# A change to a kernel

A Trainium2 kernel in raw Bass. Each change is traced through the code before it is run; then its result is given, and at the end why.

## The inputs

From the reference program:

~~~python
kernel_name = 'mk_conv_attn_hybrid_d2_conv_nchw256_r2_5fb6e2'
~~~

The reference program's inputs, by name, type and shape:

~~~text
x: float32 [8, 128, 32, 32]
L0_conv_bn_gamma: float32 [128]
L0_conv_bn_beta: float32 [128]
L0_conv_bn_mean: float32 [128]
L0_conv_bn_var: float32 [128]
L0_conv_dw_w: float32 [128]
L0_conv_pw_w: float32 [384, 128]
L0_conv_out_w: float32 [128, 128]
L0_conv_out_b: float32 [128]
L1_attn_w_qkv: float32 [384, 128]
L1_attn_w_proj: float32 [128, 128]
L1_attn_qn_w: float32 [2]
L1_attn_kn_w: float32 [2]
L1_ffn_Wr: float32 [128, 8]
L1_ffn_br: float32 [8]
L1_ffn_W1: float32 [8, 128, 128]
L1_ffn_b1: float32 [8, 128]
L1_ffn_g1: float32 [8, 128]
L1_ffn_be1: float32 [8, 128]
L1_ffn_m1: float32 [8, 128]
L1_ffn_v1: float32 [8, 128]
L1_ffn_W2: float32 [8, 128, 128]
L1_ffn_b2: float32 [8, 128]
L1_ffn_g2: float32 [8, 128]
L1_ffn_be2: float32 [8, 128]
L1_ffn_m2: float32 [8, 128]
L1_ffn_v2: float32 [8, 128]
L1_ffn_Wo: float32 [8, 128, 128]
L1_ffn_bo: float32 [8, 128]
~~~

## The kernel

This version passes the check below. Parts that the changes do not touch are left out, as marked.

~~~python
from contextlib import ExitStack
import concourse.bass as bass
from concourse import mybir
F32 = mybir.dt.float32
BF16 = mybir.dt.bfloat16
ACT = mybir.ActivationFunctionType
ALU = mybir.AluOpType
AX_X = mybir.AxisListType.X
ds = bass.ds
P = 128
B = 8
H = W = 32
T = H * W
HALF = T // 2
NT = T // P
NH0 = 4
D0 = P // NH0
NH1 = P // 2
NHB = B * NH1
# ... lines 20 to 28 left out
GUARD = 60.0
BIG = 3.0e38
INC = 16
QS = 256
STEPS = T // QS
SUB = 8
TURN = 2 * STEPS * SUB
GK = W
RB = P // GK
L_MOVE = NH0
L_EXP = 9
L_SUM = 10
L_NORM = 23
L_PV = 24
L_OUT = L_PV + SUB
TAIL = L_OUT
STACK = 12
QROWS, KROWS = STACK + 3, STACK
# ... lines 47 to 68 left out
def hybrid_kernel(nc, a, out):
# ... lines 70 to 73 left out
    qstack = nc.dram_tensor("qstack", (QROWS, NHB, T), BF16, kind="Internal").ap()
    kstack = nc.dram_tensor("kstack", (KROWS, NHB, T), BF16, kind="Internal").ap()
    attn1 = nc.dram_tensor("attn1", (NHB, 3, T), F32, kind="Internal").ap()
    with ExitStack() as ctx:
        def sb(name, shape, dt=F32):
            return ctx.enter_context(nc.sbuf_tensor(name, shape, dt))
        def sem(name):
            return ctx.enter_context(nc.semaphore(name))
        X = sb("X", [P, B, T])
        WT = sb("WT", [P, 8 * P])
        ident = sb("ident", [P, P])
        mean_w = sb("mean_w", [P, P])
# ... lines 86 to 88 left out
        qkw = sb("qkw", [P, 4])
# ... lines 90 to 92 left out
        eps_c = sb("eps_c", [P, 5])
        Yall = sb("Yall", [P, B, T])
# ... lines 95 to 116 left out
        cut = Cut()
        WR = cut([8, P])
        PRr = cut([P])
        cut = Cut(8 * 1024)
        xbn = [cut([T]) for _ in range(2)]
        parts = [cut([6, T], BF16) for _ in range(2)]
        rest0 = [cut([T]) for _ in range(2)]
        v_out = [cut([T]) for _ in range(2)]
        cut = Cut()
        E0 = [cut([NT, NH0, QS]) for _ in range(2)]
# ... lines 127 to 131 left out
        rec = cut([QS])
        rec_rest = cut([QS])
        rec_parts = cut([3, QS], BF16)
        maxima = cut([2 * NH0, GK], BF16)
        spread = cut([NT, P], BF16)
        window = cut([2 * GK - RB])
        identb = cut([P], BF16)
        cut = Cut()
        V1 = cut([NT, NHB * 3])
# ... lines 141 to 153 stand in the diff
        PR1 = [cut([CW]) for _ in range(PRING)]
        Vg = [cut([NT, VW]) for _ in range(2)]
        Oe = [Yall[:, 0, :], Yall[:, 1, :]]
        cut = Cut()
        exc = [cut([T]) for _ in range(2)]
        esq = [cut([T]) for _ in range(2)]
# ... lines 160 to 164 left out
        cut = Cut(cut.at)
# ... lines 166 to 177 left out
        def bank(k, n=1):
            return ps[:, k * HALF:(k + n) * HALF]
        c_scale0, c_bias0, c_wq, c_ck, c_t = 0, 1, 2, 4, 6
        c_A1, c_B1, c_A2, c_B2, c_sd = 8, 16, 24, 32, 40
        def cv(c, n=1):
            return CV[:, c:c + n]
        def param(name):
            if name in PARAMS:
                k = NE * PARAMS.index(name)
                return PT[:, k:k + NE]
            k = NE * len(PARAMS) + VECTORS.index(name)
            return PT[:, k:k + 1]
        def wt(what):
            k, n = {"q0": (0, P), "k0": (P, P), "v0": (2 * P, P), "out": (3 * P, P),
                    "qk1": (4 * P, 2 * P), "v1": (6 * P, P), "proj": (7 * P, P)}[what]
            return WT[:, k:k + n]
        w_loaded, ffn_w_loaded = sem("w_loaded"), sem("ffn_w_loaded")
        x_loaded_first, x_loaded_rest = sem("x_loaded_first"), sem("x_loaded_rest")
        ident_set, eps_set = sem("ident_set"), sem("eps_set")
        w_turned, w_copied = sem("w_turned"), sem("w_copied")
        param_step, param_sd = sem("param_step"), sem("param_sd")
        a_bn, a_mm, a_hi, a_rest, a_lo = [sem(n) for n in ("a_bn", "a_mm", "a_hi", "a_rest", "a_lo")]
        a_stored = [sem("a_stored_even"), sem("a_stored_odd")]
        k_loaded = [sem("k_loaded_even"), sem("k_loaded_odd")]
        v_loaded = [sem("v_loaded_even"), sem("v_loaded_odd")]
        q_loaded = [sem("q_loaded_low"), sem("q_loaded_high")]
        b_const = sem("b_constants")
        b_raw, b_max, b_moved, b_guard = [sem(n) for n in ("b_raw_scores", "b_max", "b_max_turned", "b_guard")]
        b_qk, b_exp, b_sum, b_summed = [sem(n) for n in ("b_scores", "b_exp", "b_sum", "b_sum_copied")]
        b_rec, b_rhi, b_rrest, b_rmid, b_rlo = [sem(n) for n in (
            "b_rec", "b_rec_hi", "b_rec_rest", "b_rec_mid", "b_rec_lo")]
# ... lines 209 to 215 stand in the diff
        d_loaded = [sem("d_loaded_even"), sem("d_loaded_odd")]
        d_qk, d_exp, d_mask, d_pv = [sem(n) for n in ("d_scores", "d_exp", "d_mask", "d_pv")]
        d_v, d_ev = sem("d_values"), sem("d_copied_out")
        d_stored = [sem("d_stored_even"), sem("d_stored_odd")]
        f_mm, f_dve, f_exp, f_set = [sem(n) for n in ("f_mm", "f_dve", "f_exp", "f_set")]
        f_wbps, f_wbA, f_wbV = sem("f_wb_product"), sem("f_wb_copied_act"), sem("f_wb_copied_dve")
        g_h1, g_r1, g_h2, g_r2 = [sem(n) for n in ("g_h1", "g_relu1", "g_h2", "g_relu2")]
        g_w, g_y3, g_y, g_res = [sem(n) for n in ("g_weighted", "g_third", "g_sum", "g_res")]
        out_stored = [sem("out_stored_low"), sem("out_stored_high")]
# ... lines 225 to 229 left out
        C_STORES = 13
        MASKS = [2 * sum(j == t for j, t in ch) for ch in CHUNKS]
        def wait(eng, s, v):
            if isinstance(v, int) and v <= 0:
                return
            eng.wait_ge(s, v)
        def peeled(eng, n, body):
            body(0)
            with eng.Fori(1, n) as i:
                body(i)
# ... lines 240 to 244 left out
        def in_range(i, k, lag):
            if not isinstance(i, int):
                return True
            return 0 <= i * TURN + k - lag < B // 2 * TURN
        def wait_moved(eng, i, st):
            if isinstance(i, int) and i * 2 * STEPS + st < 0:
                return
            eng.wait_ge(rs_loaded[st % 2], i * (STEPS * RS_LOADS * INC) + (st // 2 + 1) * (RS_LOADS * INC))
        class Steps:
            def __init__(self, s, names):
# ... lines 255 to 278 stand in the diff
            return ap[:, th * HALF:(th + 1) * HALF]
        def flat(ap):
            return ap.rearrange("p n t -> p (n t)")
        block = ctx.enter_context(nc.Block())
        @block.sync
        def _(sp):
            sp.dma_start(X[:, 0:2, :], x_v[:, 0:2, :]).then_inc(x_loaded_first, INC)
# ... lines 286 to 294 left out
            for k, name in enumerate(["L1_attn_qn_w", "L1_attn_kn_w"]):
                sp.dma_start(qkw[:, 2 * k:2 * k + 2],
                             a[name].rearrange("(o c) -> o c", o=1).to_broadcast([P, 2])).then_inc(w_loaded, INC)
# ... lines 298 to 317 left out
            def load_q(b, th):
                for tile, kinds in ((Q1, (0, 0, 1)), (Q2, (0, 2, 1))):
                    for r, kind in reversed(list(enumerate(kinds))):
                        src = parts0[ds(b, 1), kind, :, th * HALF:(th + 1) * HALF]\
                            .rearrange("o (n i) t -> i (o n) t", n=NH0)
                        sp.dma_start(tile[th][D0 * r:D0 * (r + 1), :, :], src).then_inc(q_loaded[th], INC)
            def load_v(b, par):
                sp.dma_start(V0[par], values0[ds(b, 1)].rearrange("o p t -> p (o t)")).then_inc(v_loaded[par], INC)
# ... lines 326 to 333 stand in the diff
                    par, q = st // STEPS, st % STEPS
                    b, sub = i * 2 + par, i * TURN + par * (TURN // 2)
                    if not (last and par == 1) and q in (1, 2):
                        sp.wait_ge(b_qk, sub * 2 + 2 * SUB * (STEPS // 2) * q)
                        load_q(b + 1, q - 1)
                    if not last and q == 3:
                        sp.wait_ge(b_qk, sub * 2 + TURN)
# ... lines 341 to 348 left out
            load_v(0, 0)
            load_k(1, 1)
            load_v(1, 1)
            feed(0)
            with sp.Fori(1, B // 2 - 1) as i:
                feed(i)
# ... lines 355 to 376 stand in the diff
                sp.dma_start(Ks[par][0:KROWS, :, :], kstack[:, ds(g * HG, HG), :]).then_inc(d_loaded[par], INC)
            def store_group(g, par):
                sp.wait_ge(d_ev, g * 2 + 2)
                for j in range(HG):
                    sp.dma_start(attn1[ds(g * HG + j, 1)].rearrange("o r t -> (o r) t"),
                                 Oe[par][32 * j:32 * j + 3, :]).then_inc(d_stored[par], INC)
# ... lines 383 to 413 left out
        def _(pool):
# ... lines 415 to 447 left out
            with pool.Fori(0, B // 2) as i:
                for par in range(2):
                    b = i * 2 + par
                    for k in range(2):
                        pool.wait_ge(a_hi, b * 5 + 4 + k)
                        pool.tensor_tensor(parts[par][:, 3 * k + 2, :], rest0[k], parts[par][:, 3 * k + 1, :],
                                           ALU.subtract).then_inc(a_lo, 1)
            def pool_b(i):
                for par in range(2):
                    g = i * 2 + par
                    pool.wait_ge(b_rmid, g + 1)
                    if par:
                        pool.wait_ge(rs_loaded[0], i * (RS_LOADS * INC) + RS_LOADS * INC)
                    else:
                        wait(pool, rs_loaded[1], i * (RS_LOADS * INC))
                    pool.tensor_tensor(rec_parts[:, 2, :], rec_rest, rec_parts[:, 1, :], ALU.subtract).then_inc(b_rlo, 1)
            peeled(pool, NSTEP // 2, pool_b)
            pool.wait_ge(b_out, NSTEP)
# ... lines 466 to 493 stand in the diff
            def pool_d(i):
                for par in range(2):
                    g = i * 2 + par
                    wait(pool, d_pv, g * NC - NC)
                    group_values(g, par)
            peeled(pool, NG // 2, pool_d)
# ... lines 500 to 503 left out
            for par in range(2):
                e_v = expand[:, par, :].rearrange("p (h d) -> p h d", d=2)
                pool.affine_select(out=e_v, in_=e_v, compare_op=ALU.not_equal, fill=1.0, base=-NH1 * par,
                                   pattern=[[-1, NH1], [0, 2]], channel_multiplier=1).then_inc(e_set, 1)
# ... lines 508 to 517 left out
        def _(act):
# ... lines 519 to 543 left out
            def act_b(i, subs):
                for k in subs:
                    K = i * TURN + k
# ... lines 547 to 559 left out
                    if k % SUB == 3 and in_range(i, k, L_SUM + SUB + 1):
                        st = (k - L_SUM - SUB - 1) // SUB
                        act.wait_ge(b_rec, i * (2 * STEPS) + st + 1)
                        wait_moved(act, i, st - 1)
                        act.activation(rec_parts[:, 0, :], rec, ACT.Copy).then_inc(b_rhi, 1)
                    if k % SUB == 4 and in_range(i, k, L_SUM + SUB + 2):
                        g = i * (2 * STEPS) + (k - L_SUM - SUB - 2) // SUB
                        act.wait_ge(b_rrest, g + 1)
                        act.activation(rec_parts[:, 1, :], rec_rest, ACT.Copy).then_inc(b_rmid, 1)
                    if in_range(i, k, L_EXP):
                        c = (k - L_EXP) % TURN
                        for hp in range(2):
                            act.wait_ge(b_qk, K * 2 + (hp + 1 - 2 * L_EXP))
                            wait(act, b_pv, K + (1 - L_EXP - 2 * SUB))
                            act.activation(E0[c // SUB % 2][:, c % SUB, 2 * hp:2 * hp + 2, :].rearrange("p n q -> p (n q)"),
                                           bank(2 + hp), ACT.Exp, scale=SCALE0).then_inc(b_exp, 1)
                    if k % SUB == L_OUT % SUB and in_range(i, k, L_OUT):
                        g0 = (k - L_OUT) // SUB
                        act.wait_ge(b_pv, i * TURN + (g0 + 1) * SUB)
                        act.activation(Yall[:, ds(i * 2 + g0 // STEPS, 1), (g0 % STEPS) * QS:(g0 % STEPS + 1) * QS]
                                       .rearrange("p o t -> p (o t)"), bank(6)[:, 0:QS], ACT.Copy).then_inc(b_out, 1)
# ... lines 581 to 615 stand in the diff
                for par in range(2):
                    for c in range(NC):
                        k = i * (2 * NC) + (par * NC + c)
                        s = (par * NC + c) % 2
                        act.wait_ge(d_qk, k + 1)
                        wait(act, d_pv, k - (PRING - 1))
                        act.activation(PR1[(par * NC + c) % PRING], bank(UPC * s, UPC), ACT.Exp).then_inc(d_exp, 1)
            peeled(act, NG // 2, act_d)
            with act.Fori(0, B // 2) as i:
                for par in range(2):
                    ED.after(act, i, f"xc{par}")
                    act.activation(esq[par], exc[par], ACT.Square).then_inc(e_act, 1)
                for par in range(2):
                    EP.after(act, i, f"var{par}")
                    act.activation(esq[par], bank(2 * par, 2), ACT.Sqrt, bias=eps_c[:, 0:1]).then_inc(e_act, 1)
# ... lines 631 to 635 left out
            def act_f(i):
                def relu2(k):
# ... lines 638 to 640 left out
                    act.activation(h2[k % 2], bank(2 + k % 2), ACT.Relu, bias=cv(c_B2 + e),
                                   scale=cv(c_A2 + e)).then_inc(g_r2, 1)
                for k in range(2 * NE):
# ... lines 644 to 646 left out
                    act.activation(h1[k % 2], bank(k % 2), ACT.Relu, bias=cv(c_B1 + e),
                                   scale=cv(c_A1 + e)).then_inc(g_r1, 1)
# ... lines 649 to 653 left out
        def _(pe):
# ... lines 655 to 661 left out
            def pe_a(i):
                for par in range(2):
                    b = i * 2 + par
                    pe.wait_ge(a_bn, b + 1)
                    for k, w in enumerate(("q0", "k0")):
                        wait(pe, a_rest, b * 2 + (k - 1))
# ... lines 668 to 670 left out
                    wait(pe, a_hi, b * 5 - 2)
                    for t in range(NT):
                        mm = pe.matmul(bank(4, 2)[:, t * P:(t + 1) * P], xbn[par][:, t * P:(t + 1) * P], wt("v0"),
                                       start=True, stop=True)
                    mm.then_inc(a_mm, 1)
            peeled(pe, B // 2, pe_a)
# ... lines 677 to 682 stand in the diff
                    if k % NH0 == 0 and in_range(i, k, L_MOVE):
                        pe.wait_ge(b_max, K)
                        wait(pe, b_guard, i * (TURN // NH0) + (k // NH0 - 1))
                        wait(pe, b_exp, K * 2 + (-1 - 2 * L_EXP))
                        for n in range(NH0):
                            mm = pe.matmul(bank(2)[3 * GK:P, n * P:(n + 1) * P],
                                           maxima[:, (k + n - L_MOVE) % SUB, :], identb, start=True, stop=True)
                        mm.then_inc(b_moved, 1)
                    if in_range(i, k, 0):
                        par, q, qb, n = k // (TURN // 2), k // SUB % STEPS, k // NH0 % 2, k % NH0
                        if k % (TURN // 2) == 0:
                            pe.wait_ge(k_loaded[par], i * (K_LOADS * INC) + K_LOADS * INC)
                        if q % 2 == 0 and k % SUB == 0:
                            pe.wait_ge(q_loaded[q // 2], (i * 2 + (par + 1)) * (Q_LOADS * INC))
                        wait(pe, b_max, K)
                        at = (q % 2) * QS + qb * P
                        for th in range(2):
# ... lines 700 to 705 stand in the diff
                            par, q, kb = c // (TURN // 2), c // SUB % STEPS, c % SUB
                            at = (q % 2) * QS
                            if k % NH0 == 0 and hp == 0 and in_range(i, k, L_MOVE):
                                wait(pe, b_guard, i * (TURN // NH0) + k // NH0)
                            if kb == 0 and hp == 0:
                                pe.wait_ge(b_guard, (i * (TURN // SUB) + ((k - L_EXP) // SUB + 1)) * (SUB // NH0))
                            wait(pe, b_exp, K * 2 + (hp - 1 - 2 * L_EXP))
# ... lines 713 to 718 left out
                            mm.then_inc(b_qk, 1)
                        if in_range(i, k, L_NORM):
                            c = (k - L_NORM) % TURN
                            if c % SUB == 0 and hp == 0:
                                wait_moved(pe, i, (k - L_NORM) // SUB)
                            wait(pe, b_norm, K * 2 + (hp - 1 - 2 * L_NORM))
# ... lines 725 to 741 stand in the diff
                        if c % (TURN // 2) == 0:
                            pe.wait_ge(v_loaded[par], (i + (k - L_PV) // TURN) * INC + INC)
                        if kb == 0:
                            wait(pe, b_out, i * (2 * STEPS) + (k - L_PV) // SUB)
                        pe.wait_ge(b_norm, K * 2 + (2 - 2 * L_PV))
                        for n in range(NH0):
                            v = kb * P + D0 * n
                            mm = pe.matmul(bank(6)[D0 * n:D0 * (n + 1), 0:QS], V0[par][:, v:v + D0], E0[sl][:, kb, n, :],
                                           start=kb == 0, stop=kb == SUB - 1, skip_group_check=True)
# ... lines 751 to 793 stand in the diff
                wait(pe, d_exp, i * (2 * NC) + (par * NC + c - 1))
                at = UPC * ((par * NC + c) % 2)
                for h in range(HG - 1):
                    for s, j, t, n in runs(CHUNKS[c], False):
                        pe.matmul(bank(at + h)[:, s * P:(s + n) * P], Ks[par][:, h, j * P:(j + 1) * P],
                                  Qs[par][:, h, t * P:(t + n) * P], start=True, stop=True)
# ... lines 800 to 850 left out
            def pe_e(i):
                def image(ap, par, th):
                    return ap[:, ds(i * 2 + par, 1), th * HALF:(th + 1) * HALF].rearrange("p o t -> p (o t)")
# ... lines 854 to 927 left out
        def _(dve):
# ... lines 929 to 936 left out
            def chain(ins):
                step[0] += 1
                ins.then_inc(param_step, 1)
                dve.wait_ge(param_step, step[0])
# ... lines 941 to 943 left out
            for c_A, c_B, k in ((c_A1, c_B1, "1"), (c_A2, c_B2, "2")):
# ... lines 945 to 947 left out
                chain(dve.tensor_tensor(cv(c_B, NE), cv(c_B, NE), cv(c_A, NE), ALU.mult))
                chain(dve.tensor_tensor(cv(c_B, NE), cv(c_B, NE), param("L1_ffn_be" + k), ALU.add))
            chain(dve.tensor_tensor(cv(c_scale0), param("L0_conv_bn_gamma"), cv(c_sd + 2 * NE), ALU.mult))
            chain(dve.tensor_tensor(cv(c_scale0), cv(c_scale0), param("L0_conv_dw_w"), ALU.mult))
            chain(dve.tensor_tensor(cv(c_bias0), param("L0_conv_bn_beta"), param("L0_conv_dw_w"), ALU.mult))
            chain(dve.tensor_tensor(cv(c_t), param("L0_conv_bn_mean"), cv(c_scale0), ALU.mult))
# ... lines 954 to 960 stand in the diff
                    wait(dve, a_mm, b * 3 - 3)
                    dve.tensor_scalar(xbn[par], X[:, ds(b, 1), :].rearrange("p o t -> p (o t)"), cv(c_scale0),
                                      cv(c_bias0), ALU.mult, ALU.add).then_inc(a_bn, 1)
                    for k in range(2):
                        dve.wait_ge(a_hi, b * 5 + (k + 1))
                        wait(dve, a_lo, b * 2 + (k - 1))
                        dve.tensor_tensor(rest0[k], bank(2 * k, 2), parts[par][:, 3 * k, :],
                                          ALU.subtract).then_inc(a_rest, 1)
# ... lines 969 to 973 left out
            def dve_b(i, subs):
                for k in subs:
                    K = i * TURN + k
                    if in_range(i, k, 0):
                        dve.wait_ge(b_raw, K + 1)
# ... lines 979 to 981 left out
                    if in_range(i, k, L_NORM):
                        c = (k - L_NORM) % TURN
                        for hp in range(2):
                            e = E0[c // SUB % 2][:, c % SUB, 2 * hp:2 * hp + 2, :].rearrange("p n q -> p (n q)")
                            dve.wait_ge(b_spread, K * 2 + (hp + 1 - 2 * L_NORM))
                            dve.tensor_tensor(e, e, bank(4 + hp), ALU.mult).then_inc(b_norm, 1)
                    if k % SUB == 2 and in_range(i, k, L_SUM + SUB):
                        g = i * (2 * STEPS) + (k - L_SUM - SUB) // SUB
                        dve.wait_ge(b_summed, g + 1)
                        wait(dve, b_rrest, g)
                        dve.reciprocal(rec, sums).then_inc(b_rec, 1)
                    if k % SUB == 3 and in_range(i, k, L_SUM + SUB + 1):
                        g = i * (2 * STEPS) + (k - L_SUM - SUB - 1) // SUB
                        dve.wait_ge(b_rhi, g + 1)
                        wait(dve, b_rlo, g)
                        dve.tensor_tensor(rec_rest, rec, rec_parts[:, 0, :], ALU.subtract).then_inc(b_rrest, 1)
            turns(dve, dve_b)
# ... lines 999 to 1053 stand in the diff
                    wait(dve, d_stored[par], i * (HG * INC))
                    dve.wait_ge(d_pv, g * NC + (CHUNK_A + 1))
                else:
                    dve.wait_ge(d_pv, g * NC + NC)
                dve.tensor_copy(half(Oe[par], hh), bank(6 + hh)).then_inc(d_ev, 1)
            def dve_d(i):
# ... lines 1060 to 1081 left out
            def dve_e(i):
# ... lines 1083 to 1088 left out
                for par in range(2):
                    xi = X[:, ds(i * 2 + par, 1), :].rearrange("p o t -> p (o t)")
                    EP.after(dve, i, f"z{par}")
                    dve.tensor_tensor(xi, xi, bank(2 * par, 2), ALU.add).then_inc(e_dve, 1)
                for par in range(2):
                    xi = X[:, ds(i * 2 + par, 1), :].rearrange("p o t -> p (o t)")
# ... lines 1095 to 1167 left out
~~~

## The check

Each version is built for the chip and then run in the instruction-level simulator with its race detector on. The run must end, and the outputs must be finite and agree with the reference within bounds. A version can fail by a data race, a semaphore race, a deadlock, NaN or inf, wrong values, a read of memory that it has not written, or a refusal by the build. The simulator fills memory that was never written with NaN and refuses most reads of bytes that still belong to an earlier tile.

## Change 1, to the kernel above

~~~diff
--- before.py
+++ after.py
@@ -141,13 +141,12 @@
         in_c = cut.at
         xc = [cut([T]) for _ in range(2)]
         sq = [cut([T]) for _ in range(2)]
-        xn = [cut([T]) for _ in range(2)]
         ss = [cut([HALF]) for _ in range(2)]
         sqa = [cut([HALF]) for _ in range(2)]
         nrm = [cut([HALF]) for _ in range(5)]
         rst = [cut([HALF]) for _ in range(5)]
-        tmp = [cut([HALF]) for _ in range(3)]
-        planes = cut([15, HALF], BF16)
+        tmp = [cut([HALF]) for _ in range(4)]
+        planes = [cut([15, HALF], BF16) for _ in range(2)]
         cut = Cut(in_c)
         Qs = [cut([HG, T], BF16) for _ in range(2)]
         Ks = [cut([HG, T], BF16) for _ in range(2)]
@@ -209,7 +208,9 @@
         rs_loaded = [sem("rs_loaded_even"), sem("rs_loaded_odd")]
         b_spread, b_norm, b_pv, b_out = [sem(n) for n in ("b_spread", "b_norm", "b_pv", "b_out")]
         c_pe, c_dve, c_act, c_pool = [sem(n) for n in ("c_pe", "c_dve", "c_act", "c_pool")]
-        c_stored, ones_set = sem("c_stored"), sem("ones_set")
+        r_pe, r_dve, r_act, r_pool = [sem(n) for n in ("r_pe", "r_dve", "r_act", "r_pool")]
+        c_stored = [sem("c_stored_low"), sem("c_stored_high")]
+        ones_set = sem("ones_set")
         e_pe, e_dve, e_act, e_pool = [sem(n) for n in ("e_pe", "e_dve", "e_act", "e_pool")]
         e_loaded, e_set = sem("e_loaded"), sem("e_set")
         d_init, d_vinit = sem("d_slots_set"), sem("d_value_slots_set")
@@ -255,24 +256,29 @@
                 self.s, self.names = s, names
             def after(self, eng, i, name):
                 wait(eng, self.s, i * len(self.names) + self.names.index(name) + 1)
+        def turn_parts(i):
+            known = isinstance(i, int)
+            return not (known and i == B // 2), not (known and i == 0)
+        def turns_c(eng, body):
+            body(0)
+            with eng.Fori(1, B // 2) as i:
+                body(i)
+            body(B // 2)
         two = (0, 1)
         five = range(5)
-        CP = Steps(c_pe, [f"{n}{p}" for n in ("z", "mean", "var", "val") for p in two] + ["qk0", "qk1"])
-        CD = Steps(c_dve, [f"{n}{p}" for n in ("x", "xc", "rec") for p in two]
-                   + [f"{n}/{th}" for th in two for n in
-                      ["rq", "rk", "n0", "n1", "n2", "n3"] + [f"g{k}" for k in range(8)]
-                      + [f"rest{k}" for k in five]])
-        CA = Steps(c_act, [f"{n}{p}" for n in ("sq", "sd", "cv") for p in two]
-                   + [f"{n}/{th}" for th in two for n in ["s0", "s1", "s2", "s3", "sd0", "sd1"]
-                      + [f"hi{k}" for k in five] + [f"mid{k}" for k in five]])
-        CG = Steps(c_pool, ["xn0", "xn1"] + [f"{n}/{th}" for th in two for n in
-                                             ["ss0", "ss1"] + [f"lo{k}" for k in five]])
+        CP = Steps(c_pe, ["z", "mean", "var", "val"])
+        CD = Steps(c_dve, ["x", "xc", "rec"])
+        CA = Steps(c_act, ["sq", "sd", "cv"])
+        CG = Steps(c_pool, ["xn"])
+        RP = Steps(r_pe, ["qk"])
+        RD = Steps(r_dve, ["rq", "rk", "n0", "n1", "n2", "n3", "rest0", "rest1", "rest2", "rest3", "guard", "rest4"])
+        RA = Steps(r_act, [f"s{k}" for k in range(4)] + ["sd0", "sd1", "abs0", "abs1"]
+                   + [f"{n}{k}" for n in ("hi", "mid") for k in range(4)] + ["hi4", "mid4"])
+        RG = Steps(r_pool, ["ss0", "ss1", "p0", "p1", "bound", "own"] + [f"lo{k}" for k in five])
         EP = Steps(e_pe, [f"{n}{p}" for n in ("den", "z", "mean", "var") for p in two])
         ED = Steps(e_dve, ["rden"] + [f"{n}{p}" for n in ("y", "x", "xc", "rec", "sum") for p in two])
         EA = Steps(e_act, [f"{n}{p}" for n in ("sq", "sd") for p in two])
         EG = Steps(e_pool, ["xn0", "xn1"])
-        def before(i, th):
-            return (i, 0) if th else (i - 1, 1)
         def hi_plane(k):
             return 3 * k
         def half(ap, th):
@@ -326,8 +332,8 @@
             def feed(i, last=False):
                 for st in range(2 * STEPS):
                     g = i * (2 * STEPS) + st
-                    sp.wait_ge(b_rlo, g + 1)
-                    for r in range(3):
+                    for r, part_made in enumerate((b_rhi, b_rmid, b_rlo)):
+                        sp.wait_ge(part_made, g + 1)
                         for n in range(NH0):
                             sp.dma_start(RS[st % 2][GK * r:GK * (r + 1), n, :], rec_parts[GK * n:GK * (n + 1), r, :])\
                                 .then_inc(rs_loaded[st % 2], INC)
@@ -355,22 +361,24 @@
             feed(B // 2 - 1, last=True)
             with sp.Fori(0, B // 2) as i:
                 for th in range(2):
-                    CG.after(sp, i, f"lo4/{th}")
+                    RG.after(sp, i * 2 + th, "lo4")
+                    pl = planes[th]
                     def rows(dram, r, k):
                         return dram[r:r + k, ds(i * P, P), th * HALF:(th + 1) * HALF].rearrange("r h t -> h r t")
                     for d in range(2):
                         q, k, r = hi_plane(d), hi_plane(2 + d), 6 * d
-                        sp.dma_start(rows(qstack, r, 3), planes[:, q:q + 1, :].to_broadcast([P, 3, HALF]))\
-                            .then_inc(c_stored, INC)
-                        sp.dma_start(rows(qstack, r + 3, 2), planes[:, q + 1:q + 2, :].to_broadcast([P, 2, HALF]))\
-                            .then_inc(c_stored, INC)
-                        sp.dma_start(rows(qstack, r + 5, 1), planes[:, q + 2:q + 3, :]).then_inc(c_stored, INC)
-                        sp.dma_start(rows(kstack, r, 3), planes[:, k:k + 3, :]).then_inc(c_stored, INC)
-                        sp.dma_start(rows(kstack, r + 3, 2), planes[:, k:k + 2, :]).then_inc(c_stored, INC)
-                        sp.dma_start(rows(kstack, r + 5, 1), planes[:, k:k + 1, :]).then_inc(c_stored, INC)
+                        sp.dma_start(rows(qstack, r, 3), pl[:, q:q + 1, :].to_broadcast([P, 3, HALF]))\
+                            .then_inc(c_stored[th], INC)
+                        sp.dma_start(rows(qstack, r + 3, 2), pl[:, q + 1:q + 2, :].to_broadcast([P, 2, HALF]))\
+                            .then_inc(c_stored[th], INC)
+                        sp.dma_start(rows(qstack, r + 5, 1), pl[:, q + 2:q + 3, :]).then_inc(c_stored[th], INC)
+                        sp.dma_start(rows(kstack, r, 3), pl[:, k:k + 3, :]).then_inc(c_stored[th], INC)
+                        sp.dma_start(rows(kstack, r + 3, 2), pl[:, k:k + 2, :]).then_inc(c_stored[th], INC)
+                        sp.dma_start(rows(kstack, r + 5, 1), pl[:, k:k + 1, :]).then_inc(c_stored[th], INC)
                     g = hi_plane(4)
-                    sp.dma_start(rows(qstack, STACK, 3), planes[:, g:g + 3, :]).then_inc(c_stored, INC)
-            sp.wait_ge(c_stored, B * C_STORES * INC)
+                    sp.dma_start(rows(qstack, STACK, 3), pl[:, g:g + 3, :]).then_inc(c_stored[th], INC)
+            for th in range(2):
+                sp.wait_ge(c_stored[th], B // 2 * C_STORES * INC)
             sp.wait_ge(d_init, 4)
             def load_group(g, par):
                 sp.dma_start(Qs[par][0:QROWS, :, :], qstack[:, ds(g * HG, HG), :]).then_inc(d_loaded[par], INC)
@@ -466,28 +474,41 @@
             pool.memset(V1, 1.0).then_inc(ones_set, 1)
             def pool_c(i):
                 for par in range(2):
-                    CD.after(pool, i, f"rec{par}")
-                    CP.after(pool, i - 1, "qk1")
-                    pool.tensor_tensor(xn[par], xc[par], sq[par], ALU.mult).then_inc(c_pool, 1)
-                for th in range(2):
-                    for k in range(2):
-                        CA.after(pool, i, f"s{2 * k + 1}/{th}")
-                        pool.tensor_tensor(ss[k], ss[k], sqa[k], ALU.add).then_inc(c_pool, 1)
-                    for k in range(5):
-                        CA.after(pool, i, f"mid{k}/{th}")
-                        r = hi_plane(k)
-                        pool.tensor_tensor(planes[:, r + 2, :], rst[k], planes[:, r + 1, :],
-                                           ALU.subtract).then_inc(c_pool, 1)
-            peeled(pool, B // 2, pool_c)
-            pool.wait_ge(c_stored, B * C_STORES * INC)
-            CP.after(pool, B // 2 - 1, "qk1")
-            CD.after(pool, B // 2 - 1, "rest4/1")
+                    n, m = i * 2 + par, i * 2 + (par - 2)
+                    front, back = turn_parts(i)
+                    q0, q1, k0, k1, _ = nrm
+                    if back:
+                        for k in range(2):
+                            RA.after(pool, m, f"s{2 * k + 1}")
+                            pool.tensor_tensor(ss[k], ss[k], sqa[k], ALU.add).then_inc(r_pool, 1)
+                        RD.after(pool, m, "n3")
+                        pool.tensor_tensor(tmp[2], q0, k0, ALU.mult).then_inc(r_pool, 1)
+                        pool.tensor_tensor(tmp[3], q1, k1, ALU.mult).then_inc(r_pool, 1)
+                        RA.after(pool, m, "abs1")
+                        pool.tensor_tensor(tmp[0], tmp[0], tmp[1], ALU.add).then_inc(r_pool, 1)
+                        RG.after(pool, m, "p1")
+                        pool.tensor_tensor(tmp[2], tmp[2], tmp[3], ALU.add).then_inc(r_pool, 1)
+                    if front:
+                        CD.after(pool, n, "rec")
+                        pool.tensor_tensor(Yall[:, ds(n, 1), :].rearrange("p o t -> p (o t)"), xc[par], sq[par],
+                                           ALU.mult).then_inc(c_pool, 1)
+                    if back:
+                        for k in range(5):
+                            RA.after(pool, m, f"mid{k}")
+                            r = hi_plane(k)
+                            pool.tensor_tensor(planes[par][:, r + 2, :], rst[k], planes[par][:, r + 1, :],
+                                               ALU.subtract).then_inc(r_pool, 1)
+            turns_c(pool, pool_c)
+            for th in range(2):
+                pool.wait_ge(c_stored[th], B // 2 * C_STORES * INC)
+            RP.after(pool, B - 1, "qk")
+            RD.after(pool, B - 1, "rest4")
             for s in range(2):
                 pool.memset(Qs[s], 0.0).then_inc(d_init, 1)
-                pool.memset(Ks[s], 1.0).then_inc(d_init, 1)
+                pool.memset(Ks[s], -1.0).then_inc(d_init, 1)
             for s in range(2):
                 pool.memset(Vg[s], 0.0).then_inc(d_vinit, 1)
-            CA.after(pool, B // 2 - 1, "cv1")
+            CA.after(pool, B - 1, "cv")
             pool.wait_ge(d_vinit, 2)
             def group_values(g, par):
                 pool.tensor_copy(Vg[par][:, :, 0:3 * HG], V1[:, :, ds(g * (3 * HG), 3 * HG)]).then_inc(d_v, 1)
@@ -581,35 +602,47 @@
             turns(act, act_b)
             def act_c(i):
                 for par in range(2):
-                    CD.after(act, i, f"xc{par}")
-                    act.activation(sq[par], xc[par], ACT.Square).then_inc(c_act, 1)
-                for par in range(2):
-                    CP.after(act, i, f"var{par}")
-                    act.activation(sq[par], bank(2 * par, 2), ACT.Sqrt, bias=eps_c[:, 0:1]).then_inc(c_act, 1)
-                for par in range(2):
-                    CP.after(act, i, f"val{par}")
-                    act.wait_ge(ones_set, 1)
-                    dst = V1[:, :, ds((i * 2 + par) * (3 * NH1), 3 * NH1)].rearrange("p s (h e) -> p s h e", e=3)
-                    act.activation(dst[:, :, :, 0:2],
-                                   bank(4 + 2 * par, 2).rearrange("p (s h d) -> p s h d", s=NT, d=2),
-                                   ACT.Copy).then_inc(c_act, 1)
-                for th in range(2):
-                    pi, pth = before(i, th)
-                    CP.after(act, i, f"qk{th}")
-                    CD.after(act, pi, f"n3/{pth}")
-                    for k in range(4):
-                        act.activation((ss, sqa)[k % 2][k // 2], bank(4 * th + k), ACT.Square).then_inc(c_act, 1)
-                    for k in range(2):
-                        CG.after(act, i, f"ss{k}/{th}")
-                        act.activation(ss[k], ss[k], ACT.Sqrt, bias=eps_c[:, 1:2], scale=0.5).then_inc(c_act, 1)
-                    wait(act, c_stored, i * (2 * C_STORES * INC) + th * (C_STORES * INC))
-                    for k in range(5):
-                        CD.after(act, i, f"n{k}/{th}" if k < 4 else f"g7/{th}")
-                        act.activation(planes[:, hi_plane(k), :], nrm[k], ACT.Copy).then_inc(c_act, 1)
-                    for k in range(5):
-                        CD.after(act, i, f"rest{k}/{th}")
-                        act.activation(planes[:, hi_plane(k) + 1, :], rst[k], ACT.Copy).then_inc(c_act, 1)
-            peeled(act, B // 2, act_c)
+                    n, m = i * 2 + par, i * 2 + (par - 2)
+                    front, back = turn_parts(i)
+                    pl = planes[par]
+                    if back:
+                        RP.after(act, m, "qk")
+                        RD.after(act, m - 1, "n3")
+                        for k in range(4):
+                            act.activation((ss, sqa)[k % 2][k // 2], bank(4 + k), ACT.Square).then_inc(r_act, 1)
+                    if front:
+                        CD.after(act, n, "xc")
+                        act.activation(sq[par], xc[par], ACT.Square).then_inc(c_act, 1)
+                    if back:
+                        for k in range(2):
+                            RG.after(act, m, f"ss{k}")
+                            act.activation(ss[k], ss[k], ACT.Sqrt, bias=eps_c[:, 1:2], scale=0.5).then_inc(r_act, 1)
+                    if front:
+                        CP.after(act, n, "var")
+                        act.activation(sq[par], bank(0, 2), ACT.Sqrt, bias=eps_c[:, 0:1]).then_inc(c_act, 1)
+                    if back:
+                        for k in range(2):
+                            RD.after(act, m, f"n{k}")
+                            act.activation(tmp[k], nrm[k], ACT.Abs, scale=cv(c_ck + k)).then_inc(r_act, 1)
+                        wait(act, c_stored[par], (i - 1) * (C_STORES * INC))
+                        for k in range(4):
+                            RD.after(act, m, f"n{k}")
+                            act.activation(pl[:, hi_plane(k), :], nrm[k], ACT.Copy).then_inc(r_act, 1)
+                        for k in range(4):
+                            RD.after(act, m, f"rest{k}")
+                            act.activation(pl[:, hi_plane(k) + 1, :], rst[k], ACT.Copy).then_inc(r_act, 1)
+                        RD.after(act, m, "guard")
+                        act.activation(pl[:, hi_plane(4), :], nrm[4], ACT.Copy).then_inc(r_act, 1)
+                    if front:
+                        CP.after(act, n, "val")
+                        act.wait_ge(ones_set, 1)
+                        dst = V1[:, :, ds(n * (3 * NH1), 3 * NH1)].rearrange("p s (h e) -> p s h e", e=3)
+                        act.activation(dst[:, :, :, 0:2], bank(2, 2).rearrange("p (s h d) -> p s h d", s=NT, d=2),
+                                       ACT.Copy).then_inc(c_act, 1)
+                    if back:
+                        RD.after(act, m, "rest4")
+                        act.activation(pl[:, hi_plane(4) + 1, :], rst[4], ACT.Copy).then_inc(r_act, 1)
+            turns_c(act, act_c)
             act.wait_ge(d_init, 4)
             act.activation(eps_c[:, 4:5], eps_c[:, 2:3], ACT.Exp)
             def act_d(i):
@@ -677,6 +710,18 @@
             pe.wait_ge(a_hi, B * 5)
             pe.wait_ge(a_rest, B * 2)
             pe.wait_ge(b_const, 14)
+            def sums_of(i, k, K):
+                if in_range(i, k, L_SUM):
+                    c = (k - L_SUM) % TURN
+                    kb, sl = c % SUB, c // SUB % 2
+                    if kb == 0:
+                        wait(pe, b_summed, i * (2 * STEPS) + (k - L_SUM) // SUB)
+                    pe.wait_ge(b_exp, K * 2 + (2 - 2 * L_SUM))
+                    for n in range(NH0):
+                        mm = pe.matmul(bank(7)[GK * n:GK * (n + 1), 0:QS],
+                                       window[:, GK - RB - RB * kb:2 * GK - RB - RB * kb], E0[sl][:, kb, n, :],
+                                       start=kb == 0, stop=kb == SUB - 1, skip_group_check=True)
+                    mm.then_inc(b_sum, 1)
             def pe_b(i, subs):
                 for k in subs:
                     K = i * TURN + k
@@ -700,6 +745,8 @@
                             mm = pe.matmul(bank(th), Q1[q // 2][0:3 * D0, n, at:at + P],
                                            half(K1[par][0:3 * D0, n, :], th), start=True, stop=True)
                         mm.then_inc(b_raw, 1)
+                    if k % NH0 == 0:
+                        sums_of(i, k, K)
                     for hp in range(2):
                         if in_range(i, k, L_EXP):
                             c = (k - L_EXP) % TURN
@@ -725,17 +772,8 @@
                             pe.matmul(bank(4 + hp), spread[0:3 * GK, c % SUB, :],
                                       RS[c // SUB % 2][0:3 * GK, 2 * hp:2 * hp + 2, :].rearrange("p n q -> p (n q)"),
                                       start=True, stop=True).then_inc(b_spread, 1)
-                    if in_range(i, k, L_SUM):
-                        c = (k - L_SUM) % TURN
-                        kb, sl = c % SUB, c // SUB % 2
-                        if kb == 0:
-                            wait(pe, b_summed, i * (2 * STEPS) + (k - L_SUM) // SUB)
-                        pe.wait_ge(b_exp, K * 2 + (2 - 2 * L_SUM))
-                        for n in range(NH0):
-                            mm = pe.matmul(bank(7)[GK * n:GK * (n + 1), 0:QS],
-                                           window[:, GK - RB - RB * kb:2 * GK - RB - RB * kb], E0[sl][:, kb, n, :],
-                                           start=kb == 0, stop=kb == SUB - 1, skip_group_check=True)
-                        mm.then_inc(b_sum, 1)
+                    if k % NH0:
+                        sums_of(i, k, K)
                     if in_range(i, k, L_PV):
                         c = (k - L_PV) % TURN
                         par, kb, sl = c // (TURN // 2), c % SUB, c // SUB % 2
@@ -751,43 +789,43 @@
                         mm.then_inc(b_pv, 1)
             turns(pe, pe_b)
             def pe_c(i):
-                def image(ap, par, th):
-                    return ap[:, ds(i * 2 + par, 1), th * HALF:(th + 1) * HALF].rearrange("p o t -> p (o t)")
-                for par in range(2):
-                    CD.after(pe, i - 1, "n3/0")
-                    CA.after(pe, i - 1, "s3/0")
-                    for th in range(2):
-                        mm = pe.matmul(bank(2 * par + th), wt("out"), image(Yall, par, th), start=True, stop=True)
-                    mm.then_inc(c_pe, 1)
-                for par in range(2):
-                    CD.after(pe, i - 1, "n3/1")
-                    CD.after(pe, i, f"x{par}")
-                    for th in range(2):
-                        mm = pe.matmul(bank(4 + 2 * par + th), mean_w[:, :], image(X, par, th), start=True, stop=True)
-                    mm.then_inc(c_pe, 1)
-                for par in range(2):
-                    CA.after(pe, i, f"sq{par}")
-                    for th in range(2):
-                        mm = pe.matmul(bank(2 * par + th), mean_w[:, :], half(sq[par], th), start=True, stop=True)
-                    mm.then_inc(c_pe, 1)
-                for par in range(2):
-                    CG.after(pe, i, f"xn{par}")
-                    for t in range(NT):
-                        mm = pe.matmul(bank(4 + 2 * par, 2)[:, t * P:(t + 1) * P], xn[par][:, t * P:(t + 1) * P],
-                                       wt("v1"), start=True, stop=True)
-                    mm.then_inc(c_pe, 1)
-                for th in range(2):
-                    if th:
-                        CA.after(pe, i, "cv1")
-                    for k in range(4):
-                        for par in range(2):
-                            mm = pe.matmul(bank(4 * th + k)[NH1 * par:NH1 * (par + 1), :],
-                                           wt("qk1")[:, NH1 * k:NH1 * (k + 1)], half(xn[par], th),
-                                           start=True, stop=True)
-                    mm.then_inc(c_pe, 1)
+                def image(ap, n, th):
+                    return ap[:, ds(n, 1), th * HALF:(th + 1) * HALF].rearrange("p o t -> p (o t)")
+                for par in range(2):
+                    n, m = i * 2 + par, i * 2 + (par - 2)
+                    front, back = turn_parts(i)
+                    if front:
+                        CA.after(pe, n - 1, "sd")
+                        for th in range(2):
+                            mm = pe.matmul(bank(th), wt("out"), image(Yall, n, th), start=True, stop=True)
+                        mm.then_inc(c_pe, 1)
+                    if back:
+                        RD.after(pe, m - 1, "n3")
+                        CG.after(pe, i * 2 - 1, "xn")
+                        for k in range(4):
+                            for im in range(2):
+                                mm = pe.matmul(bank(4 + k)[NH1 * im:NH1 * (im + 1), :],
+                                               wt("qk1")[:, NH1 * k:NH1 * (k + 1)], image(Yall, i * 2 + (im - 2), par),
+                                               start=True, stop=True)
+                        mm.then_inc(r_pe, 1)
+                    if front:
+                        CD.after(pe, n, "x")
+                        CA.after(pe, n - 1, "cv")
+                        for th in range(2):
+                            mm = pe.matmul(bank(2 + th), mean_w[:, :], image(X, n, th), start=True, stop=True)
+                        mm.then_inc(c_pe, 1)
+                        CA.after(pe, n, "sq")
+                        for th in range(2):
+                            mm = pe.matmul(bank(th), mean_w[:, :], half(sq[par], th), start=True, stop=True)
+                        mm.then_inc(c_pe, 1)
+                        CG.after(pe, n, "xn")
+                        for t in range(NT):
+                            blk = Yall[:, ds(n, 1), t * P:(t + 1) * P].rearrange("p o t -> p (o t)")
+                            mm = pe.matmul(bank(2, 2)[:, t * P:(t + 1) * P], blk, wt("v1"), start=True, stop=True)
+                        mm.then_inc(c_pe, 1)
             pe.wait_ge(b_out, NSTEP)
-            peeled(pe, B // 2, pe_c)
-            CD.after(pe, B // 2 - 1, "n3/1")
+            turns_c(pe, pe_c)
+            RD.after(pe, B - 1, "n3")
             def scores1(i, par, c):
                 if c == 0:
                     pe.wait_ge(d_loaded[par], i * (2 * INC) + 2 * INC)
@@ -954,7 +992,7 @@
             chain(dve.tensor_tensor(cv(c_bias0), cv(c_bias0), cv(c_t), ALU.subtract))
             chain(dve.tensor_scalar(cv(c_wq, 2), qkw[:, 0:2], SCALE1, None, ALU.mult))
             chain(dve.scalar_tensor_tensor(cv(c_ck, 2), qkw[:, 2:4], -1.0, qkw[:, 2:4], ALU.mult, ALU.max))
-            chain(dve.tensor_scalar(cv(c_ck, 2), cv(c_ck, 2), -(2.0 ** 0.5), None, ALU.mult))
+            chain(dve.tensor_scalar(cv(c_ck, 2), cv(c_ck, 2), 2.0 ** 0.5, None, ALU.mult))
             def dve_a(i):
                 for par in range(2):
                     b = i * 2 + par
@@ -999,55 +1037,43 @@
             dve.wait_ge(b_out, NSTEP)
             def dve_c(i):
                 for par in range(2):
-                    xi = X[:, ds(i * 2 + par, 1), :].rearrange("p o t -> p (o t)")
-                    CP.after(dve, i, f"z{par}")
-                    dve.scalar_tensor_tensor(xi, bank(2 * par, 2), param("L0_conv_out_b"), xi,
-                                             ALU.add, ALU.add).then_inc(c_dve, 1)
-                for par in range(2):
-                    xi = X[:, ds(i * 2 + par, 1), :].rearrange("p o t -> p (o t)")
-                    CP.after(dve, i, f"mean{par}")
-                    CG.after(dve, i - 1, f"xn{par}")
-                    dve.tensor_tensor(xc[par], xi, bank(4 + 2 * par, 2), ALU.subtract).then_inc(c_dve, 1)
-                for par in range(2):
-                    CA.after(dve, i, f"sd{par}")
-                    dve.reciprocal(sq[par], sq[par]).then_inc(c_dve, 1)
-                for th in range(2):
-                    pi, pth = before(i, th)
-                    for k in range(2):
-                        CA.after(dve, i, f"sd{k}/{th}")
-                        dve.reciprocal(ss[k], ss[k]).then_inc(c_dve, 1)
-                    CA.after(dve, pi, f"hi4/{pth}")
-                    wait_rest(dve, pi, pth)
-                    for k in range(4):
-                        CD.after(dve, i, ("rq", "rk")[k // 2] + f"/{th}")
-                        w = cv(c_wq + k) if k < 2 else qkw[:, k:k + 1]
-                        dve.scalar_tensor_tensor(nrm[k], bank(4 * th + k), w, ss[k // 2], ALU.mult, ALU.mult)\
-                            .then_inc(c_dve, 1)
+                    n, m = i * 2 + par, i * 2 + (par - 2)
+                    front, back = turn_parts(i)
                     q0, q1, k0, k1, guard = nrm
-                    t0, t1, t2 = tmp
-                    def g(n, ins):
-                        ins.then_inc(c_dve, 1)
-                    CD.after(dve, i, f"n3/{th}")
-                    g(0, dve.scalar_tensor_tensor(t0, q0, -1.0, q0, ALU.mult, ALU.max))
-                    g(1, dve.scalar_tensor_tensor(t1, q1, -1.0, q1, ALU.mult, ALU.max))
-                    CD.after(dve, i, f"g0/{th}")
-                    g(2, dve.tensor_scalar(t0, t0, cv(c_ck), None, ALU.mult))
-                    CD.after(dve, i, f"g2/{th}")
-                    g(3, dve.scalar_tensor_tensor(t1, t1, cv(c_ck + 1), t0, ALU.mult, ALU.add))
-                    g(4, dve.scalar_tensor_tensor(t2, q0, -1.0, k0, ALU.mult, ALU.mult))
-                    CD.after(dve, i, f"g3/{th}")
-                    g(5, dve.scalar_tensor_tensor(t0, q1, -1.0, k1, ALU.mult, ALU.mult))
-                    CD.after(dve, i, f"g5/{th}")
-                    g(6, dve.tensor_tensor(t2, t2, t0, ALU.add))
-                    CD.after(dve, i, f"g6/{th}")
-                    g(7, dve.scalar_tensor_tensor(guard, t2, -GUARD, t1, ALU.add, ALU.max))
-                    for k in range(5):
-                        CA.after(dve, i, f"hi{k}/{th}")
-                        CG.after(dve, pi, f"lo{k}/{pth}")
-                        dve.tensor_tensor(rst[k], nrm[k], planes[:, hi_plane(k), :], ALU.subtract).then_inc(c_dve, 1)
-            def wait_rest(eng, i, th):
-                CD.after(eng, i, f"rest4/{th}")
-            peeled(dve, B // 2, dve_c)
+                    if front:
+                        xi = X[:, ds(n, 1), :].rearrange("p o t -> p (o t)")
+                        CP.after(dve, n, "z")
+                        dve.scalar_tensor_tensor(xi, bank(0, 2), param("L0_conv_out_b"), xi,
+                                                 ALU.add, ALU.add).then_inc(c_dve, 1)
+                        CP.after(dve, n, "mean")
+                        CG.after(dve, n - 2, "xn")
+                        dve.tensor_tensor(xc[par], xi, bank(2, 2), ALU.subtract).then_inc(c_dve, 1)
+                    if back:
+                        for k in range(2):
+                            RA.after(dve, m, f"sd{k}")
+                            dve.reciprocal(ss[k], ss[k]).then_inc(r_dve, 1)
+                        RA.after(dve, m - 1, "hi4")
+                        RD.after(dve, m - 1, "rest4")
+                        for k in range(4):
+                            RD.after(dve, m, ("rq", "rk")[k // 2])
+                            w = cv(c_wq + k) if k < 2 else qkw[:, k:k + 1]
+                            dve.scalar_tensor_tensor(nrm[k], bank(4 + k), w, ss[k // 2], ALU.mult, ALU.mult)\
+                                .then_inc(r_dve, 1)
+                    if front:
+                        CA.after(dve, n, "sd")
+                        dve.reciprocal(sq[par], sq[par]).then_inc(c_dve, 1)
+                    if back:
+                        def rest(k):
+                            RA.after(dve, m, f"hi{k}")
+                            RG.after(dve, m - 1, f"lo{k}")
+                            dve.tensor_tensor(rst[k], nrm[k], planes[par][:, hi_plane(k), :], ALU.subtract)\
+                                .then_inc(r_dve, 1)
+                        for k in range(4):
+                            rest(k)
+                        RG.after(dve, m, "own")
+                        dve.scalar_tensor_tensor(guard, tmp[2], GUARD, tmp[0], ALU.add, ALU.min).then_inc(r_dve, 1)
+                        rest(4)
+            turns_c(dve, dve_c)
             def copy_out(i, par, hh):
                 g = i * 2 + par
                 if hh == 0:
~~~

### Trace

1. The hunks in order.
 - Buffers: `xn` is removed, `tmp` grows to four and `planes` becomes two.
 - Semaphores: `r_*` is added and `c_stored` is split in two.
 - Steps: `turn_parts` and `turns_c` are added; C* counts per image, R* per half of an image pair.
 - `feed`: each part of `rec_parts` gets its own wait.
 - SP stores: they use `planes[th]` and `c_stored[th]`.
 - Pool: `xn` goes into `Yall`, new products use `tmp`, and `Ks` is filled with -1.
 - ACT: new order, with `Abs` into `tmp`.
 - PE phase B: `sums_of` moves ahead of the scores when `k % NH0 == 0`.
 - PE phase C: banks 0-3 serve the front, banks 4-7 the back.
 - DVE: the sign of `c_ck` flips and the guard uses `min`.

2. Space in phase C. V1 is 8·1536·4 = 49152 B. Then xc 8192, sq 8192, ss 4096, sqa 4096, nrm 10240, rst 10240, tmp 8192 and planes 30720 give 83968. The arena reaches 133120 B. X, Yall, WT, ident and mean_w add 70656, so phase C needs at least 203776 B against about 212992. The rest must hold buffers whose lines are left out. The visible ones (`qkw`, `eps_c`) are tiny, so no overflow is shown.

3. Step names against issue order.
 - RD: two reciprocals, n0-n3, rest0-rest3, guard, rest4. This matches its 12 names.
 - RA: four squares, sd0-1, abs0-1, hi0-3, mid0-3, hi4, mid4. This matches 18.
 - RG: ss0, ss1, p0, p1, bound, own, lo0-4. This matches 11.
 - CP z, mean, var, val; CD x, xc, rec; CA sq, sd, cv. All agree.

4. `feed`: can a load overwrite RS while PE still reads it? Part 0 of step g leaves after `b_rhi`, which waits on `b_rec` of g. DVE issues that reciprocal at k = 8g+18, after norms for k up to 8g+17, each waiting on `b_spread`. The slot's last read for g-2 is at k = 8(g-2)+30 = 8g+14. It is finished. ACT rewrites `rec_parts` only after `wait_moved(act, i, st - 1)`, so the previous loads have landed. Steps of one parity therefore do not overlap on `rs_loaded`.

5. `sums_of` early: can PE wait on work behind itself? At k it waits for 2k-18 exps, the chunk k-10, whose scores PE made at k-1. The tight case is k = 8g+20, since ACT at 8g+19 first does `b_rhi` and needs `b_rec` from DVE at 8g+18. That needs spread at 8g+18 and sums finished at 8g+17, both earlier on PE. Each k still makes one `sums_of` call, so accumulation order is unchanged.

6. Banks 0-3, image n. z waits for `sd` of n-1, the last reader of banks 0-1. mean waits for `cv` of n-1 and `x` of n. var follows `sq`, hence `xc`, hence `x`; val follows `xn`, hence `xc`. Each overwrite follows its bank's last reader.

7. Banks 4-7. `qk` waits for n3 of m-1. DVE needs sd1 before n0, and sd1 comes through ss1 after s3, so ACT has left all four banks before DVE reads any. For phase D, `RD.after(pe, B - 1, "n3")` also implies `cv` of image 7, since ACT issued it before the squares of m = 7.

8. Yall as the home of xn: is the input of z lost? Pool writes image n after `rec`, which follows `x` and so z. `qk` at turn i waits for `xn` of 2i-1, which covers images 2i-2 and 2i-1. Oe takes images 0 and 1 only after `d_pv`, behind the last `qk` on PE.

9. tmp, nrm and rst. abs of m waits for n0 of m, which DVE issues after guard of m-1; that guard waited for own. Pool rewrites `tmp[2]` after n3 of m, so after guard of m-1. `own` reads p0 and p1 behind `RG.after(pool, m, "p1")`. nrm is rewritten after hi4 and rest4 of m-1. rst waits for lo of m-1, which follows mid.

10. planes and stores. ACT waits for `(i - 1)*208` on `c_stored[par]`: 0 at i=1, 208 at i=2, 624 at i=4. Stores at the last trip end at 832 each, which Pool and SP await. One store group per semaphore is in flight.

11. Cycle test of a middle trip. PE z, qk; DVE x; PE mean; DVE xc; ACT squares, sq; Pool ss; ACT sqrt; PE var; ACT sd; DVE n0-n3, rec; ACT abs, hi; Pool bound, own, xn; DVE rest, guard; ACT mid, hi4; PE val; ACT cv; DVE rest4; ACT mid4; Pool lo4. Every wait points backwards.

12. Edges. Trip 0 has only the front, trip 4 only the back, both with plain integers. At i=1 in the loop, m-1 = -1, and `RD.after(pe, m - 1, "n3")` asks for -12+6 = -6; the hi4 wait asks for -1. `wait` skips only plain integers, so these become waits on loop values. If a negative count is accepted and read as signed, they pass at once and need nothing earlier; read as unsigned they would hang. The printed lines do not settle this, and the Trainium skill does not say. The arithmetic meaning is satisfied.

13. Values. The old guard max(-own-60, -bound) met Ks rows of 1; the new min(own+60, bound) meets -1, the same product. `c_ck` is now positive, so `Abs` with that scale gives |q|·ck. Rows past 15 in Qs stay zero. `Abs` is among the functions the Trainium skill's ScalarE page puts in every table set. Pool's new operands are all SBUF, within the PSUM page's ban on GpSimd.

14. The forecast is a pass. The riskiest new access is `xn` over `Yall`, closed by `CD.after(pool, n, "rec")` and `CG.after(pe, i * 2 - 1, "xn")`. The remaining doubts are the negative loop waits at i=1, then unseen space.

Verdict before the run: it passes the check (chance of passing: 69 in 100).

### Result

The version was refused by the build.

~~~text
AssertionError: matmul with a register-addressed operand needs every operand at partition 0; out starts at partition 64
  line 686, in hybrid_kernel: @block.tensor
  line 827, in _: turns_c(pe, pe_c)
  line 265, in turns_c: body(i)
  line 807, in pe_c: mm = pe.matmul(bank(4 + k)[NH1 * im:NH1 * (im + 1), :],
~~~

## Trying a fix

The build refuses the `qk` matmul at line 807 in `pe_c`, called by `body(i)` at line 265 inside the loop of `turns_c`. Its moving operand is now `image(Yall, i * 2 + (im - 2), par)`, addressed by the loop register through `ds(n, 1)`. For `im` = 1 the output `bank(4 + k)[NH1 * im:NH1 * (im + 1), :]` starts at partition 64. The old `half(xn[par], th)` had a fixed address; moving `xn` into `Yall` set the fault off. The other register-addressed matmuls of `pe_c` write from partition 0. To get past this refusal, a repair must fix the address, or the output partition. Two fixed `xn` buffers would not do: image 2i replaces image 2i-2 before `qk` of `par` 1 reads its second half. Plain integers for all five turns, given in `turns_c`, keep layout and schedule.

~~~diff
--- before.py
+++ after.py
@@ -261,8 +261,6 @@
             return not (known and i == B // 2), not (known and i == 0)
         def turns_c(eng, body):
-            body(0)
-            with eng.Fori(1, B // 2) as i:
+            for i in range(B // 2 + 1):
                 body(i)
-            body(B // 2)
         two = (0, 1)
         five = range(5)
~~~

Every phase C turn on PE, ACT, DVE and Pool now has constant addresses, so the output at partition 64 is as legal as it was with fixed `xn`. Bodies, order and counts stay the same, and the negative waits at i = 1 are skipped as integers. SP keeps its loop with nonnegative counts. The risks are longer instruction streams, the DVE block that the refused build may not have reached, and a race in the new schedule. A pass is likely. Chance of passing: 79 in 100.

The patched version passed the check.

The run confirms that constant addresses cure the fault for the check and that the rest of change 1, with these constant addresses and race detector included, passes in the simulator; the patched version was not run on a chip. No order is added. The patch gives up the rolled phase C loop on PE, ACT, DVE and Pool for longer instruction streams. Calling all five bodies with plain integers only in `pe` would meet the same rule, but no run tested that.

## Why change 1 failed

The rule that decides the case comes from the build's message, which ties a register-addressed matmul operand to a start at partition 0 for all its operands. Before the change the same upper-half output was legal because `half(xn[par], th)` had a fixed address, and the matmuls that read through `image` wrote whole banks from partition 0. Body 0 has no back half, so it could not show the fault.

On a chip. The build refuses this version, so no program exists and nothing reaches a chip.

The trace in hindsight. Step 8 left the gap. It took up `xn` in `Yall` only as a question of lifetime: "`qk` at turn i waits for `xn` of 2i-1". That ordering is right, but the form of the new operand was not examined. Step 13 checked operand legality only for Pool ("Pool's new operands are all SBUF"), so the changed TensorE operand went unchecked.

The printed diff puts the two facts side by side: a `ds` on a loop value in the moving operand, and an output slice that starts at `NH1 * im`.

The pass that step 14 forecast did not come. The step named the right access, `xn` over `Yall`, but closed it with two ordering waits that say nothing about addressing.

The recounts hold: 203776 B in step 2, the step name counts in step 3, 208, 624 and 832 in step 10, and -6 and -1 in step 12. The runs do not settle the doubt of step 12. The failing version was not executed, and in the patched version `i` is a plain integer in every body that `turns_c` calls, so `wait` skips those two counts.

To carry over. When a matmul operand moves from a fixed buffer to a slice indexed by a loop value, check the start partition of every operand of that matmul, its output included: with any operand register-addressed, this build refuses the matmul unless every operand starts at partition 0.
